# A change to a kernel

A Trainium2 kernel in raw Bass for eight cores. Each change is traced through the code before it is run; then its result is given, and at the end why.

## The inputs

From the reference program:

~~~python
kernel_name = 'mk_seq_preln_d1_jaxref_1024_6e5ddd'
def setup_inputs(seed: int = 0):
    np.random.seed(seed)
    _w = jnp.asarray
    def _L0_attn_setup():
        import jax, jax.numpy as jnp
        import numpy as np
        EMBED_DIM = 1024
        SEQ_LEN = 2048
        BATCH = 4
        TOPK = 32
        key = jax.random.key(seed)
        ks = jax.random.split(key, 9)
        E = EMBED_DIM
        w = lambda k: jax.random.normal(k, (E, E), dtype=jnp.float32) * 0.02
        return {'x': jax.random.normal(ks[0], (BATCH, SEQ_LEN, E), dtype=jnp.float32), 'Wq': w(ks[1]), 'bq': jnp.zeros((E,), jnp.float32), 'Wk': w(ks[2]), 'bk': jnp.zeros((E,), jnp.float32), 'Wv': w(ks[3]), 'bv': jnp.zeros((E,), jnp.float32), 'Wo': w(ks[4]), 'bo': jnp.zeros((E,), jnp.float32)}
    _L0_attn_in = _L0_attn_setup()
    def _L0_ffn_setup():
        import jax, jax.numpy as jnp
        import numpy as np
        HIDDEN = 1024
        INNER = 4096
        def _weight_quant(w):
            scale = 1.0 / jnp.clip(jnp.mean(jnp.abs(w)), 1e-05)
            wq = jnp.clip(jnp.round(w * scale), -1.0, 1.0) / scale
            return w + jax.lax.stop_gradient(wq - w)
        def _act_quant(x):
            scale = 127.0 / jnp.clip(jnp.max(jnp.abs(x), axis=-1, keepdims=True), 1e-05)
            xq = jnp.clip(jnp.round(x * scale), -128.0, 127.0) / scale
            return x + jax.lax.stop_gradient(xq - x)
        def _bitlinear(x, w):
            return jnp.einsum('bsi,oi->bso', _act_quant(x), _weight_quant(w))
        key = jax.random.key(seed)
        k0, k1, k2, k3 = jax.random.split(key, 4)
        x = jax.random.normal(k0, (4, 2048, HIDDEN), dtype=jnp.float32)
        w_gate = jax.random.normal(k1, (INNER, HIDDEN), dtype=jnp.float32) / np.sqrt(HIDDEN)
        w_up = jax.random.normal(k2, (INNER, HIDDEN), dtype=jnp.float32) / np.sqrt(HIDDEN)
        w_down = jax.random.normal(k3, (HIDDEN, INNER), dtype=jnp.float32) / np.sqrt(INNER)
        return {'x': x, 'w_gate': w_gate, 'w_up': w_up, 'w_down': w_down}
    _L0_ffn_in = _L0_ffn_setup()
    _d = {
        "L0_attn_x": _L0_attn_in["x"],
        "L0_attn_Wq": _L0_attn_in["Wq"],
        "L0_attn_bq": _L0_attn_in["bq"],
        "L0_attn_Wk": _L0_attn_in["Wk"],
        "L0_attn_bk": _L0_attn_in["bk"],
        "L0_attn_Wv": _L0_attn_in["Wv"],
        "L0_attn_bv": _L0_attn_in["bv"],
        "L0_attn_Wo": _L0_attn_in["Wo"],
        "L0_attn_bo": _L0_attn_in["bo"],
        "L0_ffn_w_gate": _L0_ffn_in["w_gate"],
        "L0_ffn_w_up": _L0_ffn_in["w_up"],
        "L0_ffn_w_down": _L0_ffn_in["w_down"],
    }
    _x0 = _d["L0_attn_x"]
    _d["L0_attn_x"] = jax.random.normal(jax.random.fold_in(jax.random.key(seed), 1), (8, 2048, 1024), dtype=_x0.dtype)
    del _x0
    return _d
~~~

## The kernel

This version passes the check below. Parts that the changes do not touch are left out, as marked.

~~~python
import itertools
import numpy as np
from contextlib import ExitStack
import concourse.bass as bass
import concourse.mybir as mybir
from concourse.bass_utils import run_bass_kernel_spmd
F32 = mybir.dt.float32
BF16 = mybir.dt.bfloat16
F8 = mybir.dt.float8e4
U8 = mybir.dt.uint8
ALU = mybir.AluOpType
AF = mybir.ActivationFunctionType
AX = mybir.AxisListType
S, E, INNER = 2048, 1024, 4096
NT = S // 128
NE = E // 128
# ... lines 17 to 24 left out
PASSES = [("A", i) for i in range(32)]
# ... lines 26 to 28 left out
N_PASS = len(PASSES)
# ... lines 30 to 36 left out
def _pe_order():
    o = [("x", t) for t in range(4)] + [("q", 0)] + [("x", t) for t in range(4, 8)] + [("q", 1)]
    o += [("x", t) for t in range(8, 16)] + [("s", 0), ("s", 1), ("s", 2)]
    o += [("w", i) for i in range(8)]
# ... lines 41 to 51 stand in the diff
    for kind, t in _pe_order():
        for part in range(parts.get(kind, 0)):
            use[kind, t, part] = n
            n += 1
    return use
# ... lines 57 to 63 stand in the diff
    with stack:
        _build(nc, stack)
    return nc
def _build(nc, big):
# ... lines 68 to 81 stand in the diff
        return big.enter_context(nc.semaphore(name))
    with ExitStack() as st:
        xn_fm = sbuf(st, "xn_fm", [128, NE, S], BF16)
        with ExitStack() as st2:
            Wv = sbuf(st2, "Wv", [128, NE, E], BF16)
            Wo = sbuf(st2, "Wo", [128, NE, E], BF16)
# ... lines 88 to 90 left out
    with ExitStack() as st:
        Wq = sbuf(st, "Wq", [128, NE, E], BF16)
# ... lines 93 to 97 left out
    stg = [sbuf(big, f"stg{i}", [128, 2048], F32) for i in range(3)]
    with ExitStack() as st:
        M_sb = sbuf(st, "M_sb", [128, NE, E], BF16)
    with ExitStack() as st:
        sbuf(st, "pt_hole", [128, 4096], U8)
        PT_m = [sbuf(st, f"PT_m{i}", [128, 16, 128], BF16) for i in range(2)]
    sg = [sbuf(big, f"sg{i}", [128, 512], F32) for i in range(2)]
    kq = [sbuf(big, f"kq{i}", [128, 2048], BF16) for i in range(3)]
    with ExitStack() as st:
# ... lines 107 to 113 stand in the diff
    with ExitStack() as st:
        sbuf(st, "brow_hole", [128, 12288], U8)
        brow = sbuf(st, "brow", [1, E], BF16)
    k_fm = [sbuf(big, f"k_fm{i}", [128, NI, 128], BF16) for i in range(4)]
    with ExitStack() as st:
        xs = [sbuf(st, f"xs{i}", [128, E], F32) for i in range(6)]
# ... lines 120 to 129 left out
    gt, ut = (gt0, gt1), (ut0, ut1)
    dt8 = [sbuf(big, f"dt{i}", [128, 8192], F8) for i in range(2)] + dt_hi
    f8o = [sbuf(big, f"f8o{i}", [128, 2048], F8) for i in range(2)] + f8x
# ... lines 133 to 139 left out
    bn1 = [sbuf(big, f"bn1{i}", [128, 12], F32) for i in range(2)]
    mv = sbuf(big, "mv", [128, NT, 2], F32)
    rstd = sbuf(big, "rstd", [128, NT], F32)
    rcol, rs, negm = (sbuf(big, n, [128, NT], F32) for n in ("rcol", "rs", "negm"))
# ... lines 144 to 156 left out
    def psum(st, name, shape, dt=F32):
        return st.enter_context(nc.psum_tensor(name, shape, dt))
    psA = [psum(big, f"psA{i}", [128, 1024]) for i in range(2)]
    psC0 = psum(big, "psC0", [128, 1024])
    with ExitStack() as st:
        psT = [psum(st, f"psT{i}", [128, 8, 128], BF16) for i in range(2)]
    psC1 = psum(big, "psC1", [128, 1024])
    psM = (psA[0], psA[1], psC0)
    psD = (psC0, psC1, psA[0], psA[1])
    d_wq = [sem(f"d_wq{i}") for i in range(4)]
# ... lines 167 to 174 stand in the diff
    d_gt = [sem(f"d_gt{i}") for i in range(2)]
    d_ut = [sem(f"d_ut{i}") for i in range(2)]
    d_dt = [sem(f"d_dt{i}") for i in range(4)]
    d_kt = [sem(f"d_kt{i}") for i in range(3)]
    d_x2l = [sem(f"d_x2l{i}") for i in range(2)]
    d_y = [sem(f"d_y{i}") for i in range(2)]
    v_one, v_bs, v_bn, g_const, g_ve, g_rstd, v_xn = (
        sem("v_one"), sem("v_bs"), sem("v_bn"), sem("g_const"), sem("g_ve"), sem("g_rstd"),
        sem("v_xn"))
    v_pb, p_m, a_m, p_c, a_c, p_r, a_r, p_pa, a_pa, p_brow, a_brow = (
        sem("v_pb"), sem("p_m"), sem("a_m"), sem("p_c"), sem("a_c"), sem("p_r"), sem("a_r"),
        sem("p_pa"), sem("a_pa"), sem("p_brow"), sem("a_brow"))
    p_t, a_t = sem("p_t"), sem("a_t")
    v_tk, v_neg, v_bm, v_msk, a_exp, p_av, v_rinv, v_x2 = (
        sem("v_tk"), sem("v_neg"), sem("v_bm"), sem("v_msk"), sem("a_exp"), sem("p_av"),
        sem("v_rinv"), sem("v_x2"))
    v_b2, v_mv2, g_ve2, g_rs2, g_nmr, a_cen, v_qa, v_qx, a_tx, v_xq = (
        sem("v_b2"), sem("v_mv2"), sem("g_ve2"), sem("g_rs2"), sem("g_nmr"), sem("a_cen"),
        sem("v_qa"), sem("v_qx"), sem("a_tx"), sem("v_xq"))
    a_ps, g_clip, g_q, v_ws, v_mn, v_mean = (sem("a_ps"), sem("g_clip"), sem("g_q"), sem("v_ws"),
                                             sem("v_mn"), sem("v_mean"))
    v_scl, p_g, p_u, a_sg, v_h, v_hm, v_hq, a_th, v_kq, p_dn, v_sd, v_y = (
        sem("v_scl"), sem("p_g"), sem("p_u"), sem("a_sg"), sem("v_h"), sem("v_hm"), sem("v_hq"),
        sem("a_th"), sem("v_kq"), sem("p_dn"), sem("v_sd"), sem("v_y"))
    with nc.Block() as blk:
        @blk.gpsimd
        def _(e):
# ... lines 202 to 210 stand in the diff
            e.dma_start(out=bkb[:], in_=bk_d[:, :]).then_inc(d_bias, 16)
            e.dma_start(out=bvb[:], in_=bv_d[:, :]).then_inc(d_bias, 16)
            def rstd1(t):
                e.wait_ge(v_bn, t + 1)
                e.tensor_scalar(out=rstd[:, t:t + 1], in0=mv[:, t, 1:2], scalar1=EPS, scalar2=None,
                                op0=ALU.add).then_inc(g_ve, 1)
# ... lines 217 to 219 left out
                e.tensor_tensor(out=rstd[:, t:t + 1], in0=rstd[:, t:t + 1], in1=mhalf[:],
                                op=ALU.pow).then_inc(g_rstd, 1)
# ... lines 222 to 236 stand in the diff
                                op0=ALU.add).then_inc(g_ve2, 1)
                e.wait_ge(g_ve2, t + 1)
                e.tensor_tensor(out=rstd[:, t:t + 1], in0=rstd[:, t:t + 1], in1=mhalf[:],
                                op=ALU.pow).then_inc(g_rs2, 1)
# ... lines 241 to 260 stand in the diff
                e.wait_ge(d_st[n % 3], 16 * (n // 3 + 1))
                e.wait_ge(v_mean, 1 + w // 2)
                e.tensor_scalar(out=stg[n % 3][:], in0=stg[n % 3][:], scalar1=wm[:, w:w + 1],
# ... lines 264 to 266 left out
                if k >= 4:
                    e.wait_ge(d_f8[k % 4], 16 * (k // 4))
                e.tensor_scalar(out=f8o[k % 4][:], in0=stg[n % 3][:], scalar1=ws8[:, w:w + 1],
# ... lines 270 to 363 stand in the diff
            x2_load(1)
            for c in range(NT):
# ... lines 366 to 373 left out
        def _(e):
            e.wait_ge(d_wk[1], 16)
            for t in range(NT):
                if t >= 6:
                    e.wait_ge(v_xn, t - 5)
                e.dma_start(out=xs[t % 6][:], in_=x_d[t * 128:(t + 1) * 128, :]
# ... lines 380 to 386 stand in the diff
                    e.wait_ge(a_ps, i + 1)
# ... lines 388 to 394 stand in the diff
                    e.wait_ge(v_kq, hh + 1)
# ... lines 396 to 409 stand in the diff
        @blk.tensor
        def _(e):
# ... lines 412 to 462 left out
            def trans_xq(t):
                e.wait_ge(v_xq, t + 1)
                ps = pst("r", t)
                for j in range(8):
                    mm = e.transpose(ps[:, j, :], xq[t % 2][:, j * 128:(j + 1) * 128], eye[:])
                mm.then_inc(p_t, 1)
            def qprime(t4):
                e.wait_ge(a_t, PST["x", 4 * t4 + 3, 0] + 1)
                for p in range(4):
                    ps = psa("q", t4, p)
                    for jj in range(2):
                        jt = 2 * p + jj
                        for ic in range(NE):
                            mm = e.matmul(ps[:, jj * 512:(jj + 1) * 512],
                                          M_sb[:, ic, jt * 128:(jt + 1) * 128],
                                          xn_fm[:, ic, t4 * 512:(t4 + 1) * 512],
                                          start=(ic == 0), stop=(ic == NE - 1))
                    mm.then_inc(p_pa, 1)
# ... lines 481 to 490 left out
            def scores(t):
                e.wait_ge(a_t, PST["x", 15, 0] + 1)
                e.wait_ge(a_pa, PSA["q", t // 4, 3] + 1)
                for hf in range(2):
                    ps = psa("s", t, hf)
                    for kk in range(2):
                        ks = hf * 1024 + kk * 512
                        for jc in range(NE):
                            mm = e.matmul(ps[:, kk * 512:(kk + 1) * 512], qx[:, t, jc, :],
                                          xn_fm[:, jc, ks:ks + 512],
                                          start=(jc == 0), stop=(jc == NE - 1))
                    mm.then_inc(p_pa, 1)
# ... lines 503 to 513 left out
            def mean_bcast(w):
                pst("m", w)
                e.wait_ge(v_ws, (7, 13)[w])
                b = 512 * (PST["m", w, 0] % 2)
                a, z = ((0, 2), (2, 3))[w]
                for p in range(3):
                    mm = e.matmul(psC1[:, b:b + z - a], ones[:], wsb[:, p, a:z], start=(p == 0),
                                  stop=(p == 2))
                mm.then_inc(p_t, 1)
# ... lines 523 to 585 left out
            scores(6)
            vprime(11, 16)
            scores(7)
            e.wait_ge(a_pa, PSA["v", 15, 0] + 1)
            attnv(0)
# ... lines 591 to 637 stand in the diff
                c = 4 * g + cc
                m = 4 * n + cc
                if cc == 0:
                    e.wait_ge(d_gt[i], 16 * (n // 2 + 1))
                    e.wait_ge(d_ut[i], 16 * (n // 2 + 1))
# ... lines 643 to 662 left out
            def down(g):
                for cc in range(4):
# ... lines 665 to 674 left out
                    elif cc == 0:
                        e.wait_ge(v_x2, NT)
                    elif cc == 1:
                        e.wait_ge(a_t, len(PST))
                    for oh in range(2):
                        for ic in range(NI):
                            if c == 0 and oh == 0 and ic % 8 == 0:
                                e.wait_ge(d_dt[ic // 8], 16)
# ... lines 683 to 689 left out
            trans_p(15)
# ... lines 691 to 704 stand in the diff
            for g in range(2, N_GRP):
# ... lines 706 to 711 left out
        def _(e):
# ... lines 713 to 729 left out
            def pt_out(t):
                if t >= 4:
                    e.wait_ge(p_av, t - 3)
                for hf in range(2):
                    n = PST["p", t, hf]
                    e.wait_ge(p_t, n + 1)
                    e.activation(out=PT[t][:, 8 * hf:8 * hf + 8, :], in_=psT[n % 2][:],
                                 func=AF.Copy, bias=0.0, scale=1.0).then_inc(a_t, 1)
            def xq_out(t):
                n = PST["r", t, 0]
                e.wait_ge(p_t, n + 1)
                e.activation(out=qx[:, t, :, :], in_=psT[n % 2][:], func=AF.Copy, bias=0.0, scale=1.0
                             ).then_inc(a_t, 1)
            def qprime(t4, pairs):
# ... lines 744 to 758 left out
            def scores(t):
# ... lines 760 to 770 left out
            def a_pass():
                i = next(a_no)
                n = PASS_NO["A", i]
                e.wait_ge(d_st[n % 3], 16 * (n // 3 + 1))
                e.activation(out=stg[n % 3][:], in_=stg[n % 3][:], func=AF.Abs, bias=0.0, scale=1.0,
                             accum_out=acc[:, i:i + 1]).then_inc(a_ps, 1)
            def mean_out(w):
                n = PST["m", w, 0]
                a, z = ((0, 2), (2, 3))[w]
                e.wait_ge(p_t, n + 1)
                e.activation(out=wm[:, a:z], in_=psC1[:, 512 * (n % 2):512 * (n % 2) + z - a],
                             func=AF.Copy, bias=0.0, scale=1.0 / (E * INNER)).then_inc(a_t, 1)
# ... lines 783 to 797 left out
            def softmax(t):
                e.wait_ge(v_msk, t + 1)
                e.activation(out=P_sb[t % 3][:], in_=P_sb[t % 3][:], func=AF.Exp,
                             bias=negm[:, t:t + 1], scale=1.0, accum_out=rs[:, t:t + 1]
                             ).then_inc(a_exp, 1)
            def ln2_center(t):
# ... lines 804 to 810 stand in the diff
                e.activation(out=cen[t % 2][:], in_=cen[t % 2][:], func=AF.Identity,
                             bias=m32c[:], scale=qs[:, t:t + 1]).then_inc(a_tx, 1)
            def gu_load(g, oc):
# ... lines 814 to 817 left out
                else:
                    e.wait_ge(v_msk, NT - 1 + oc)
# ... lines 820 to 829 stand in the diff
                e.wait_ge(p_g, m + 1)
# ... lines 831 to 853 left out
            scores(1)
            a_pass()
            scores(2)
            a_pass()
# ... lines 858 to 878 stand in the diff
            pt_out(0)
            softmax(1)
            pt_out(1)
# ... lines 882 to 887 stand in the diff
            vprime(5)
            softmax(2)
# ... lines 890 to 900 stand in the diff
            pt_out(3)
            vprime(10)
            a_pass()
            scores(6)
# ... lines 905 to 1001 stand in the diff
            gu_load(0, 1)
            softmax(15)
            pt_out(15)
# ... lines 1005 to 1019 stand in the diff
                if 33 <= m <= 36:
# ... lines 1021 to 1031 left out
        def _(e):
# ... lines 1033 to 1040 left out
            for t in range(NT):
                e.wait_ge(d_x[t % 6], 16 * (t // 6 + 1))
                e.bn_stats(out=bn1[t % 2][:, 0:6], in_=xs[t % 6][:, 0:512]).then_inc(v_bs, 1)
                e.bn_stats(out=bn1[t % 2][:, 6:12], in_=xs[t % 6][:, 512:1024]).then_inc(v_bs, 1)
                e.wait_ge(v_bs, 2 * t + 2)
                e.bn_aggr(out=mv[:, t, :], in_=bn1[t % 2][:]).then_inc(v_bn, 1)
# ... lines 1047 to 1055 left out
            e.tensor_scalar(out=pbb[:, 0:1], in0=pbp[:, 8:9], scalar1=SCALE_QK, scalar2=None,
                            op0=ALU.mult).then_inc(v_pb, 1)
            def top8(t, r):
# ... lines 1059 to 1069 left out
            def mask(t):
                e.wait_ge(v_tk, 7 * t + 7)
                e.tensor_scalar(out=negm[:, t:t + 1], in0=t8[:, 0:1], scalar1=-1.0, scalar2=None,
                                op0=ALU.mult).then_inc(v_neg, 1)
# ... lines 1074 to 1077 left out
                e.tensor_scalar(out=P_sb[t % 3][:], in0=S_sb[t % 3][:], scalar1=pbp[:, 9:10],
                                scalar2=NEG_BIG, op0=ALU.is_lt, op1=ALU.mult).then_inc(v_bm, 1)
                e.wait_ge(v_bm, t + 1)
                e.tensor_tensor(out=P_sb[t % 3][:], in0=P_sb[t % 3][:], in1=S_sb[t % 3][:], op=ALU.add
                                ).then_inc(v_msk, 1)
            def x2_sum(t):
                e.wait_ge(a_exp, t + 1)
# ... lines 1085 to 1100 stand in the diff
                e.wait_ge(a_cen, t + 1)
                e.reduce_max(out=qinvx[:, t:t + 1], in_=cen[t % 2][:], axis=AX.X,
                             apply_absolute_value=True).then_inc(v_qa, 1)
                e.wait_ge(v_qa, t + 1)
                e.tensor_scalar(out=qinvx[:, t:t + 1], in0=qinvx[:, t:t + 1], scalar1=1e-5,
                                scalar2=1.0 / 127.0, op0=ALU.max, op1=ALU.mult).then_inc(v_qx, 1)
                e.wait_ge(v_qx, 2 * t + 1)
                e.reciprocal(out=qs[:, t:t + 1], in_=qinvx[:, t:t + 1]).then_inc(v_qx, 1)
            def ln2_out(t):
                e.wait_ge(a_tx, t + 1)
                if t >= 2:
                    e.wait_ge(p_t, PST["r", t - 2, 0] + 1)
                e.tensor_scalar(out=xq[t % 2][:], in0=cen[t % 2][:], scalar1=M32, scalar2=None,
                                op0=ALU.subtract).then_inc(v_xq, 1)
            def mean_sum(w):
# ... lines 1116 to 1129 left out
            def mean_all(w):
# ... lines 1131 to 1135 left out
                e.tensor_scalar(out=wnm[:, a:z], in0=wm[:, a:z], scalar1=-1.0, scalar2=None,
                                op0=ALU.mult).then_inc(v_mn, 1)
                e.tensor_scalar(out=ws8[:, a:z], in0=wm[:, a:z], scalar1=1.0 / TSC, scalar2=None,
                                op0=ALU.mult).then_inc(v_mn, 1)
                e.wait_ge(v_mn, 3 * w + 3)
                e.reciprocal(out=ws8[:, a:z], in_=ws8[:, a:z]).then_inc(v_mean, 1)
            for s in range(7):
                for r in range(4):
# ... lines 1144 to 1149 stand in the diff
            top8(7, 3)
# ... lines 1151 to 1226 stand in the diff
            top8(15, 1)
            top8(15, 2)
            top8(15, 3)
            mask(15)
# ... lines 1231 to 1275 left out
            def y_out(g, cc):
# ... lines 1277 to 1279 left out
                e.tensor_scalar(out=scld[:, c:c + 1], in0=scld[:, c:c + 1], scalar1=wm[:, 2:3],
                                scalar2=None, op0=ALU.mult).then_inc(v_sd, 1)
# ... lines 1282 to 1284 left out
                e.scalar_tensor_tensor(out=x2l[c % 2][:], in0=psD[cc][:],
                                       scalar=scld[:, c:c + 1], in1=x2l[c % 2][:],
                                       op0=ALU.mult, op1=ALU.add).then_inc(v_y, 1)
# ... lines 1288 to 1292 left out
            x2_sum(15)
            for m in range(2, 64):
                g, oc, cc = m // 32, m % 32 // 4, m % 4
                if m == 32:
# ... lines 1297 to 1311 stand in the diff
                if 31 <= m <= 34:
# ... lines 1313 to 1338 left out
def kernel(L0_attn_x, L0_attn_Wq, L0_attn_bq, L0_attn_Wk, L0_attn_bk,
           L0_attn_Wv, L0_attn_bv, L0_attn_Wo, L0_attn_bo,
           L0_ffn_w_gate, L0_ffn_w_up, L0_ffn_w_down):
# ... lines 1342 to 1360 stand in the diff
    nc = build_core_program()
# ... lines 1362 to 1365 left out
~~~

## The check

Each version is built for the chip and then run in the instruction-level simulator with its race detector on. The run must end, and the outputs must be finite and agree with the reference within bounds. A version can fail by a data race, a semaphore race, a deadlock, NaN or inf, wrong values, a read of memory that it has not written, or a refusal by the build. The simulator fills memory that was never written with NaN and refuses most reads of bytes that still belong to an earlier tile.

## Change 1, to the kernel above

~~~diff
--- before.py
+++ after.py
@@ -41,11 +41,12 @@
     o += [("v", 0), ("v", 1), ("s", 3), ("p", 0), ("p", 1), ("v", 2), ("v", 3), ("v", 4), ("s", 4)]
     o += [("v", 5), ("v", 6), ("p", 2), ("v", 7), ("s", 5), ("v", 8), ("v", 9), ("p", 3), ("v", 10)]
     o += [("s", 6)] + [("v", t) for t in range(11, 16)] + [("s", 7)]
-    o += [("p", 4), ("p", 5), ("q", 2), ("s", 8), ("p", 6), ("s", 9), ("m", 0), ("p", 7), ("s", 10)]
-    o += [("r", 0), ("r", 1), ("p", 8), ("s", 11), ("p", 9), ("r", 2), ("r", 3), ("q", 3), ("s", 12)]
-    o += [("p", 10), ("r", 4), ("r", 5), ("s", 13), ("p", 11), ("r", 6), ("r", 7), ("s", 14)]
-    o += [("p", 12), ("s", 15), ("p", 13), ("p", 14), ("p", 15), ("r", 8), ("r", 9), ("r", 10)]
-    o += [("r", 11), ("m", 1)] + [("r", t) for t in range(12, 16)] + [("k", c) for c in range(4)]
+    o += [("p", 4), ("p", 5), ("m", 0), ("q", 2), ("s", 8), ("p", 6), ("s", 9), ("p", 7), ("s", 10)]
+    o += [("p", 8), ("s", 11), ("r", 0), ("p", 9), ("q", 3), ("s", 12), ("r", 1)]
+    o += [("p", 10), ("s", 13), ("r", 2), ("p", 11), ("s", 14), ("r", 3)]
+    o += [("p", 12), ("s", 15), ("p", 13), ("r", 4), ("p", 14), ("r", 5), ("p", 15)]
+    o += [("r", t) for t in range(6, 11)] + [("m", 1)] + [("r", t) for t in range(11, 16)]
+    o += [("k", c) for c in range(4)]
     return o
 def _bank_uses(parts):
     n, use = 0, {}
@@ -57,7 +58,9 @@
 PSA = _bank_uses({"q": 4, "s": 2, "w": 1, "v": 1})
 PST = _bank_uses({"x": 1, "p": 2, "r": 1, "m": 1, "k": 4})
 N_PSA = len(PSA)
-N_LN2A = 8
+N_LN2A = 6
+def ln2_slot(t):
+    return (0, t) if t < N_LN2A else ((t - N_LN2A) % 3, (t - N_LN2A) // 3 + (0 if (t - N_LN2A) % 3 else N_LN2A))
 def build_core_program():
     nc = bass.Bass("TRN2", target_bir_lowering=False)
     stack = ExitStack()
@@ -68,14 +71,14 @@
     def din(name, shape):
         return nc.dram_tensor(name, shape, F32, kind="ExternalInput").ap()
     x_d = din("x", [S, E])
-    wq_d, wk_d, wv_d, wo_d = (din(n, [128, NE, E]) for n in ("wq_r", "wk_r", "wv_r", "wo_r"))
-    ffn_d = (din("wg_r", [128, 16, 2048]), din("wu_r", [128, 16, 2048]), din("wd_r", [128, 16, 2048]))
+    wq_d, wk_d, wv_d, wo_d = (din(n, [4, 128, 2, E]) for n in ("wq_r", "wk_r", "wv_r", "wo_r"))
+    ffn_d = tuple(din(n, [16, 128, 2048]) for n in ("wg_r", "wu_r", "wd_r"))
     bq_d, bk_d, bv_d = (din(n, [128, NE]) for n in ("bq_r", "bk_r", "bv_r"))
     bo_d = din("bo_r", [1, E])
     eye_d = din("eye", [128, 128])
     y_d = nc.dram_tensor("y", [S, E], F32, kind="ExternalOutput").ap()
     scr_x2 = nc.dram_tensor("scr_x2", [S, E], F32, kind="Internal").ap()
-    scr_t = [nc.dram_tensor("scr_t" + n, [128, 16, 2048], F8, kind="Internal").ap() for n in "gud"]
+    scr_t = [nc.dram_tensor("scr_t" + n, [16, 128, 2048], F8, kind="Internal").ap() for n in "gud"]
     def sbuf(st, name, shape, dt):
         return st.enter_context(nc.sbuf_tensor(name, shape, dt))
     def sem(name):
@@ -107,7 +110,8 @@
         Wk = sbuf(st, "Wk", [128, NE, E], BF16)
         Wp = sbuf(st, "Wp", [128, NE, E], BF16)
     with ExitStack() as st:
-        x2r = [sbuf(st, f"x2r{i}", [128, E], F32) for i in range(3)]
+        x2r = [sbuf(st, f"x2r{i}", [128, E], F32) for i in range(2)]
+        xd = [sbuf(st, "xd", [128, E], F32)] + x2r
         cen = [sbuf(st, f"cen{i}", [128, E], F32) for i in range(2)]
         xq = [sbuf(st, f"xq{i}", [128, E], BF16) for i in range(2)]
         PT_r = [sbuf(st, f"PT_r{i}", [128, 16, 128], BF16) for i in range(2)]
@@ -167,8 +171,8 @@
     d_wk = [sem(f"d_wk{i}") for i in range(4)]
     d_wvo, d_bias, d_bo = sem("d_wvo"), sem("d_bias"), sem("d_bo")
     d_x = [sem(f"d_x{i}") for i in range(6)]
-    d_xr = [sem(f"d_xr{i}") for i in range(3)]
-    d_x2s = [sem(f"d_x2s{i}") for i in range(3)]
+    d_xr = [sem(f"d_xr{i}") for i in range(2)]
+    d_x2s = [sem(f"d_x2s{i}") for i in range(2)]
     d_st = [sem(f"d_st{i}") for i in range(3)]
     d_xd = [sem(f"d_xd{i}") for i in range(3)]
     d_f8 = [sem(f"d_f8{i}") for i in range(4)]
@@ -202,9 +206,9 @@
             e.memset(mhalf[:], -0.5).then_inc(g_const, 1)
             e.memset(m32c[:], M32).then_inc(g_const, 1)
             for i in range(4):
-                e.dma_start(out=Wq[:, 2 * i:2 * i + 2, :], in_=wq_d[:, 2 * i:2 * i + 2, :]
+                e.dma_start(out=Wq[:, 2 * i:2 * i + 2, :], in_=wq_d[i]
                             ).then_inc(d_wq[i], 16)
-                e.dma_start(out=Wk[:, 2 * i:2 * i + 2, :], in_=wk_d[:, 2 * i:2 * i + 2, :]
+                e.dma_start(out=Wk[:, 2 * i:2 * i + 2, :], in_=wk_d[i]
                             ).then_inc(d_wk[i], 16)
             e.dma_start(out=eye[:], in_=eye_d[:, :]).then_inc(d_bias, 16)
             e.dma_start(out=bqb[:], in_=bq_d[:, :]).then_inc(d_bias, 16)
@@ -222,15 +226,11 @@
             for t in range(12):
                 rstd1(t)
             for i in range(4):
-                e.dma_start(out=Wv[:, 2 * i:2 * i + 2, :], in_=wv_d[:, 2 * i:2 * i + 2, :]
+                e.dma_start(out=Wv[:, 2 * i:2 * i + 2, :], in_=wv_d[i]
                             ).then_inc(d_wvo, 16)
-                e.dma_start(out=Wo[:, 2 * i:2 * i + 2, :], in_=wo_d[:, 2 * i:2 * i + 2, :]
+                e.dma_start(out=Wo[:, 2 * i:2 * i + 2, :], in_=wo_d[i]
                             ).then_inc(d_wvo, 16)
                 rstd1(12 + i)
-            def x2_store(t):
-                e.wait_ge(v_x2, t + 1)
-                e.dma_start(out=scr_x2[t * 128:(t + 1) * 128, :], in_=x2r[t % 3][:]
-                            ).then_inc(d_x2s[t % 3], 16)
             def rstd_2(t):
                 e.wait_ge(v_mv2, t + 1)
                 e.tensor_scalar(out=rstd[:, t:t + 1], in0=mv[:, t, 1:2], scalar1=EPS, scalar2=None,
@@ -241,20 +241,6 @@
                 e.wait_ge(g_rs2, t + 1)
                 e.tensor_scalar(out=mv[:, t, 0:1], in0=mv[:, t, 0:1], scalar1=rstd[:, t:t + 1],
                                 scalar2=-1.0, op0=ALU.mult, op1=ALU.mult).then_inc(g_nmr, 1)
-            def xr_load(t):
-                if t >= 3:
-                    e.wait_ge(d_x2s[t % 3], 16 * (t // 3))
-                if 3 <= t < N_LN2A + 3:
-                    e.wait_ge(a_cen, t - 2)
-                e.dma_start(out=x2r[t % 3][:], in_=x_d[t * 128:(t + 1) * 128, :]
-                            ).then_inc(d_xr[t % 3], 16)
-            def xd_load(t):
-                if t < N_LN2A + 3:
-                    e.wait_ge(d_x2s[t % 3], 16 * (6 if t % 3 == 0 else 5))
-                else:
-                    e.wait_ge(a_cen, t - 2)
-                e.dma_start(out=x2r[t % 3][:], in_=scr_x2[t * 128:(t + 1) * 128, :]
-                            ).then_inc(d_xd[t % 3], 16)
             def b_pass(k):
                 n = PASS_NO["B", k]
                 w = chunk_of("B", k)[0]
@@ -270,94 +256,41 @@
                                 scalar2=None, op0=ALU.mult, saturate=False).then_inc(g_q, 1)
             e.wait_ge(p_c, 1)
             e.dma_start(out=brow[:], in_=bo_d[:, :]).then_inc(d_bo, 16)
-            for t in range(3):
-                xr_load(t)
-            x2_store(0)
-            x2_store(1)
             rstd_2(0)
+            for k in range(0, 4):
+                b_pass(k)
             rstd_2(1)
-            x2_store(2)
-            xr_load(3)
-            xr_load(4)
-            x2_store(3)
+            for k in range(4, 8):
+                b_pass(k)
             rstd_2(2)
-            for k in range(0, 2):
+            for k in range(8, 12):
                 b_pass(k)
-            xr_load(5)
-            x2_store(4)
             rstd_2(3)
-            xr_load(6)
-            for k in range(2, 4):
-                b_pass(k)
-            x2_store(5)
-            x2_store(6)
-            for k in range(4, 6):
+            for k in range(12, 17):
                 b_pass(k)
             rstd_2(4)
-            xr_load(7)
-            for k in range(6, 9):
+            for k in range(17, 22):
                 b_pass(k)
-            x2_store(7)
             rstd_2(5)
-            xr_load(8)
-            for k in range(9, 11):
+            for k in range(22, 32):
                 b_pass(k)
-            rstd_2(6)
-            xr_load(9)
-            for k in range(11, 13):
+            for t in range(N_LN2A, NT):
+                rstd_2(t)
+            for k in range(32, 48):
                 b_pass(k)
-            x2_store(8)
-            rstd_2(7)
-            for k in range(13, 16):
-                b_pass(k)
-            xr_load(10)
-            x2_store(9)
-            xr_load(11)
-            xr_load(12)
-            for k in range(16, 18):
-                b_pass(k)
-            x2_store(10)
-            for k in range(18, 20):
-                b_pass(k)
-            xr_load(13)
-            x2_store(11)
-            xr_load(14)
-            for k in range(20, 22):
-                b_pass(k)
-            x2_store(12)
-            xr_load(15)
-            for k in range(22, 26):
-                b_pass(k)
-            x2_store(13)
-            for k in range(26, 30):
-                b_pass(k)
-            x2_store(14)
-            xd_load(8)
-            xd_load(10)
-            for k in range(30, 32):
-                b_pass(k)
-            x2_store(15)
-            xd_load(9)
-            for t in range(8, NT):
-                rstd_2(t)
-                if t + 3 < NT:
-                    xd_load(t + 3)
-                if t >= 14:
-                    for k in range(32 + 8 * (t - 14), 40 + 8 * (t - 14)):
-                        b_pass(k)
             for i in range(4):
                 for j in range(4):
                     e.wait_ge(d_f8[j], 16 * (9 if i == 0 else 12))
                 if i >= 1:
                     e.wait_ge(g_q, 48)
-                e.dma_start(out=dt8[i][:], in_=scr_t[2][:, 4 * i:4 * i + 4, :].rearrange(
-                    "p a x -> p (a x)")).then_inc(d_dt[i], 16)
+                e.dma_start(out=dt8[i][:].rearrange("p (a x) -> p a x", a=4), in_=scr_t[2][4 * i:4 * i + 4].rearrange("a p x -> p a x")
+                            ).then_inc(d_dt[i], 16)
             def x2_load(c):
                 if c >= 2:
                     e.wait_ge(d_y[c % 2], 16 * (c // 2))
                 else:
-                    for i in range(3):
-                        e.wait_ge(d_x2s[i], 16 * (6 if i == 0 else 5))
+                    for i in range(2):
+                        e.wait_ge(d_x2s[i], 16 * 8)
                 e.dma_start(out=x2l[c % 2][:], in_=scr_x2[c * 128:(c + 1) * 128, :]
                             ).then_inc(d_x2l[c % 2], 16)
             x2_load(0)
@@ -380,7 +313,7 @@
                             ).then_inc(d_x[t % 6], 16)
             def stage_load(n):
                 w, j = chunk_of(*PASSES[n])
-                e.dma_start(out=stg[n % 3][:], in_=ffn_d[w][:, j, :]).then_inc(d_st[n % 3], 16)
+                e.dma_start(out=stg[n % 3][:], in_=ffn_d[w][j]).then_inc(d_st[n % 3], 16)
             def pass_out(n):
                 kind, i = PASSES[n]
                 if kind == "A":
@@ -388,7 +321,7 @@
                 else:
                     w, j = chunk_of(kind, i)
                     e.wait_ge(g_q, i + 1)
-                    e.dma_start(out=scr_t[w][:, j, :], in_=f8o[i % 4][:]).then_inc(d_f8[i % 4], 16)
+                    e.dma_start(out=scr_t[w][j], in_=f8o[i % 4][:]).then_inc(d_f8[i % 4], 16)
             def k_trans(g, cc):
                 for hf in range(2):
                     hh = 2 * (4 * g + cc) + hf
@@ -396,14 +329,98 @@
                     e.wait_ge(p_dn, 4 * (g - 1) + cc + 1)
                     e.dma_start_transpose(out=k_fm[cc][:, 16 * hf:16 * hf + 16, :], in_=kq[hh % 3][:]
                                           ).then_inc(d_kt[hh % 3], 16)
+            def x2_store(t):
+                e.wait_ge(v_x2, t + 1)
+                e.dma_start(out=scr_x2[t * 128:(t + 1) * 128, :], in_=x2r[t % 2][:]
+                            ).then_inc(d_x2s[t % 2], 16)
+            def xr_load(t):
+                if t >= 2:
+                    e.wait_ge(d_x2s[t % 2], 16 * (t // 2))
+                e.dma_start(out=x2r[t % 2][:], in_=x_d[t * 128:(t + 1) * 128, :]
+                            ).then_inc(d_xr[t % 2], 16)
+            def xd_load(t):
+                i = ln2_slot(t)[0]
+                e.wait_ge(d_x2s[t % 2], 16 * (t // 2 + 1))
+                if t < N_LN2A + 1:
+                    if t >= 1:
+                        e.wait_ge(a_cen, t)
+                elif t < N_LN2A + 3:
+                    e.wait_ge(d_x2s[i - 1], 16 * 8)
+                else:
+                    e.wait_ge(a_cen, t - 2)
+                e.dma_start(out=xd[i][:], in_=scr_x2[t * 128:(t + 1) * 128, :]).then_inc(d_xd[i], 16)
+            def stage(a, z):
+                for n in range(a, z):
+                    if n >= 3:
+                        pass_out(n - 3)
+                    if n < N_PASS:
+                        stage_load(n)
             e.wait_ge(p_c, 1)
-            for n in range(3):
-                stage_load(n)
-            for n in range(3, N_PASS):
-                pass_out(n - 3)
-                stage_load(n)
-            for n in range(N_PASS - 3, N_PASS):
-                pass_out(n)
+            xr_load(0)
+            xr_load(1)
+            stage(0, 33)
+            x2_store(0)
+            xr_load(2)
+            stage(33, 35)
+            x2_store(1)
+            xd_load(0)
+            xr_load(3)
+            stage(35, 37)
+            x2_store(2)
+            xr_load(4)
+            stage(37, 40)
+            x2_store(3)
+            xr_load(5)
+            xd_load(1)
+            stage(40, 43)
+            x2_store(4)
+            xr_load(6)
+            stage(43, 46)
+            x2_store(5)
+            xr_load(7)
+            xd_load(2)
+            stage(46, 49)
+            x2_store(6)
+            xr_load(8)
+            stage(49, 53)
+            x2_store(7)
+            xr_load(9)
+            xd_load(3)
+            stage(53, 60)
+            x2_store(8)
+            xr_load(10)
+            stage(60, 62)
+            x2_store(9)
+            xr_load(11)
+            xd_load(4)
+            stage(62, 67)
+            x2_store(10)
+            xr_load(12)
+            stage(67, 69)
+            x2_store(11)
+            xr_load(13)
+            xd_load(5)
+            stage(69, 73)
+            x2_store(12)
+            xr_load(14)
+            stage(73, 77)
+            x2_store(13)
+            xr_load(15)
+            stage(77, 80)
+            x2_store(14)
+            x2_store(15)
+            xd_load(6)
+            xd_load(7)
+            xd_load(8)
+            xd_load(9)
+            stage(80, 83)
+            xd_load(10)
+            xd_load(11)
+            xd_load(12)
+            xd_load(13)
+            xd_load(14)
+            xd_load(15)
+            stage(83, 99)
             for g in range(1, N_GRP):
                 for cc in range(4):
                     k_trans(g, cc)
@@ -591,47 +608,45 @@
             trans_p(4)
             attnv(1)
             trans_p(5)
+            mean_bcast(0)
             qprime(2)
             scores(8)
             attnv(2)
             trans_p(6)
             scores(9)
-            mean_bcast(0)
             attnv(3)
             trans_p(7)
             attnv(4)
             scores(10)
-            trans_xq(0)
-            trans_xq(1)
             attnv(5)
             attnv(6)
             trans_p(8)
             scores(11)
+            trans_xq(0)
             attnv(7)
             trans_p(9)
-            trans_xq(2)
-            trans_xq(3)
             qprime(3)
             scores(12)
+            trans_xq(1)
             attnv(8)
             trans_p(10)
-            trans_xq(4)
-            trans_xq(5)
             attnv(9)
             scores(13)
+            trans_xq(2)
             attnv(10)
             trans_p(11)
-            trans_xq(6)
-            trans_xq(7)
             attnv(11)
             scores(14)
+            trans_xq(3)
             trans_p(12)
             attnv(12)
             scores(15)
             trans_p(13)
             attnv(13)
+            trans_xq(4)
             trans_p(14)
             attnv(14)
+            trans_xq(5)
             def gateup(g, oc, cc):
                 n = 8 * g + oc
                 i = oc % 2
@@ -691,14 +706,12 @@
             attnv(15)
             for m in range(2, 32):
                 gateup(0, m // 4, m % 4)
-                if m % 3 == 2 and m >= 11:
-                    trans_xq(8 + (m - 11) // 3)
-                if m == 21:
+                if m >= 8 and m % 5 in (0, 3):
+                    trans_xq(6 + (m - 8) // 5 * 2 + (m - 8) % 5 // 2)
+                if m == 19:
                     mean_bcast(1)
             for m in range(32):
                 gateup(1, m // 4, m % 4)
-                if m == 0:
-                    trans_xq(15)
                 if 1 <= m <= 4:
                     for q in range(4):
                         trans_k(m - 1, q)
@@ -804,7 +817,7 @@
                 e.wait_ge(g_nmr, t + 1)
                 if t >= 2:
                     e.wait_ge(v_xq, t - 1)
-                e.activation(out=cen[t % 2][:], in_=x2r[t % 3][:], func=AF.Identity,
+                e.activation(out=cen[t % 2][:], in_=xd[ln2_slot(t)[0]][:], func=AF.Identity,
                              bias=mv[:, t, 0:1], scale=rstd[:, t:t + 1]).then_inc(a_cen, 1)
             def ln2_round(t):
                 e.wait_ge(v_qx, 2 * t + 2)
@@ -820,10 +833,12 @@
                 if g == 0:
                     for j in range(4):
                         e.wait_ge(d_f8[j], 16 * (oc + 1))
-                e.dma_start(out=gt[i][:].bitcast(U8), in_=scr_t[0][:, 2 * oc:2 * oc + 2, :].rearrange(
-                    "p a x -> p (a x)").bitcast(U8)).then_inc(d_gt[i], 16)
-                e.dma_start(out=ut[i][:].bitcast(U8), in_=scr_t[1][:, 2 * oc:2 * oc + 2, :].rearrange(
-                    "p a x -> p (a x)").bitcast(U8)).then_inc(d_ut[i], 16)
+                e.dma_start(out=gt[i][:].rearrange("p (a x) -> p a x", a=2).bitcast(U8),
+                            in_=scr_t[0][2 * oc:2 * oc + 2].rearrange("a p x -> p a x").bitcast(U8)
+                            ).then_inc(d_gt[i], 16)
+                e.dma_start(out=ut[i][:].rearrange("p (a x) -> p a x", a=2).bitcast(U8),
+                            in_=scr_t[1][2 * oc:2 * oc + 2].rearrange("a p x -> p a x").bitcast(U8)
+                            ).then_inc(d_ut[i], 16)
             def silu(g, oc, cc):
                 c = 4 * g + cc
                 m = 32 * g + 4 * oc + cc
@@ -858,21 +873,25 @@
             wprime(0)
             a_pass()
             wprime(1)
+            a_pass()
             wprime(2)
             a_pass()
             wprime(3)
+            a_pass()
             wprime(4)
+            softmax(0)
             a_pass()
             wprime(5)
-            softmax(0)
+            a_pass()
             wprime(6)
             a_pass()
             wprime(7)
+            a_pass()
             e.wait_ge(p_brow, 1)
             e.activation(out=brow[0:1, :], in_=psC0[0:1, :], func=AF.Copy, bias=0.0, scale=1.0
                          ).then_inc(a_brow, 1)
-            a_pass()
             vprime(0)
+            a_pass()
             vprime(1)
             a_pass()
             scores(3)
@@ -882,6 +901,7 @@
             vprime(2)
             a_pass()
             vprime(3)
+            a_pass()
             vprime(4)
             a_pass()
             scores(4)
@@ -890,11 +910,13 @@
             a_pass()
             vprime(6)
             pt_out(2)
+            a_pass()
             vprime(7)
             a_pass()
             scores(5)
             a_pass()
             vprime(8)
+            a_pass()
             vprime(9)
             softmax(3)
             a_pass()
@@ -905,97 +927,86 @@
             vprime(11)
             a_pass()
             vprime(12)
+            a_pass()
             softmax(4)
             vprime(13)
             a_pass()
             vprime(14)
+            a_pass()
             vprime(15)
             a_pass()
             scores(7)
+            a_pass()
             a_pass()
             pt_out(4)
             softmax(5)
             a_pass()
             pt_out(5)
             a_pass()
-            a_pass()
+            mean_out(0)
             qprime(2, range(2))
-            a_pass()
-            a_pass()
+            softmax(6)
             qprime(2, range(2, 4))
-            a_pass()
             scores(8)
-            a_pass()
-            softmax(6)
-            a_pass()
-            a_pass()
-            a_pass()
+            pt_out(6)
             softmax(7)
+            scores(9)
+            a_pass()
             ln2_center(0)
-            pt_out(6)
-            a_pass()
-            ln2_center(1)
-            scores(9)
-            ln2_round(0)
-            a_pass()
-            mean_out(0)
             pt_out(7)
             softmax(8)
+            a_pass()
+            ln2_round(0)
+            scores(10)
+            ln2_center(1)
+            a_pass()
+            pt_out(8)
+            softmax(9)
+            scores(11)
+            a_pass()
             ln2_round(1)
+            xq_out(0)
+            pt_out(9)
+            a_pass()
             ln2_center(2)
-            scores(10)
-            a_pass()
-            xq_out(0)
+            qprime(3, range(2))
+            softmax(10)
+            qprime(3, range(2, 4))
+            a_pass()
+            scores(12)
+            ln2_round(2)
             xq_out(1)
+            pt_out(10)
+            a_pass()
+            softmax(11)
             ln2_center(3)
-            ln2_round(2)
-            softmax(9)
-            pt_out(8)
+            scores(13)
+            a_pass()
             ln2_round(3)
-            scores(11)
-            a_pass()
+            xq_out(2)
+            pt_out(11)
+            a_pass()
+            softmax(12)
             ln2_center(4)
-            a_pass()
-            pt_out(9)
-            xq_out(2)
+            scores(14)
+            a_pass()
+            ln2_round(4)
             xq_out(3)
-            ln2_round(4)
-            softmax(10)
+            pt_out(12)
+            a_pass()
+            a_pass()
+            scores(15)
+            softmax(13)
+            pt_out(13)
             ln2_center(5)
             a_pass()
-            qprime(3, range(2))
-            ln2_center(6)
-            qprime(3, range(2, 4))
-            scores(12)
-            a_pass()
             ln2_round(5)
-            pt_out(10)
-            ln2_round(6)
-            softmax(11)
             xq_out(4)
-            xq_out(5)
-            ln2_center(7)
-            a_pass()
-            scores(13)
-            pt_out(11)
-            a_pass()
-            ln2_round(7)
-            softmax(12)
-            xq_out(6)
-            xq_out(7)
-            a_pass()
-            scores(14)
-            a_pass()
-            pt_out(12)
-            softmax(13)
-            a_pass()
-            scores(15)
-            pt_out(13)
             a_pass()
             gu_load(0, 0)
             softmax(14)
             pt_out(14)
-            a_pass()
+            xq_out(5)
             a_pass()
             silu(0, 0, 0)
             silu(0, 0, 1)
@@ -1005,15 +1016,15 @@
             for m in range(2, 64):
                 g, oc, cc = m // 32, m % 32 // 4, m % 4
                 silu(g, oc, cc)
-                if m >= 7 and m % 3 == 1 and m <= 28:
-                    ln2_center(8 + (m - 7) // 3)
-                if m >= 9 and m % 3 == 0 and m <= 30:
-                    ln2_round(8 + (m - 9) // 3)
-                if m >= 12 and m % 3 == 0 and m <= 33:
-                    xq_out(8 + (m - 12) // 3)
-                if m in (2, 4, 6):
+                if 3 <= m < 28 and m % 5 in (0, 3):
+                    ln2_center(6 + (m - 3) // 5 * 2 + (m - 3) % 5 // 2)
+                if 5 <= m < 30 and m % 5 in (0, 2):
+                    ln2_round(6 + (m - 5) // 5 * 2 + (m - 5) % 5 // 2)
+                if 8 <= m < 33 and m % 5 in (0, 3):
+                    xq_out(6 + (m - 8) // 5 * 2 + (m - 8) % 5 // 2)
+                if m == 2:
                     a_pass()
-                if m == 22:
+                if m == 20:
                     mean_out(1)
                 if 30 <= m <= 33:
                     h_round(0, m - 30)
@@ -1085,16 +1096,15 @@
                 e.reciprocal(out=rs[:, t:t + 1], in_=rs[:, t:t + 1]).then_inc(v_rinv, 1)
                 e.wait_ge(v_rinv, t + 1)
                 e.wait_ge(p_av, t + 1)
-                e.wait_ge(d_xr[t % 3], 16 * (t // 3 + 1))
-                e.scalar_tensor_tensor(out=x2r[t % 3][:], in0=psC0[:], scalar=rs[:, t:t + 1],
-                                       in1=x2r[t % 3][:], op0=ALU.mult, op1=ALU.add
+                e.wait_ge(d_xr[t % 2], 16 * (t // 2 + 1))
+                e.scalar_tensor_tensor(out=x2r[t % 2][:], in0=psC0[:], scalar=rs[:, t:t + 1],
+                                       in1=x2r[t % 2][:], op0=ALU.mult, op1=ALU.add
                                        ).then_inc(v_x2, 1)
             def ln2_stats(t):
-                e.wait_ge(v_x2, t + 1)
-                if t >= N_LN2A:
-                    e.wait_ge(d_xd[t % 3], 16 * ((t - N_LN2A) // 3 + 1))
-                e.bn_stats(out=bn1[t % 2][:, 0:6], in_=x2r[t % 3][:, 0:512]).then_inc(v_b2, 1)
-                e.bn_stats(out=bn1[t % 2][:, 6:12], in_=x2r[t % 3][:, 512:1024]).then_inc(v_b2, 1)
+                i, use = ln2_slot(t)
+                e.wait_ge(d_xd[i], 16 * (use + 1))
+                e.bn_stats(out=bn1[t % 2][:, 0:6], in_=xd[i][:, 0:512]).then_inc(v_b2, 1)
+                e.bn_stats(out=bn1[t % 2][:, 6:12], in_=xd[i][:, 512:1024]).then_inc(v_b2, 1)
                 e.wait_ge(v_b2, 2 * t + 2)
                 e.bn_aggr(out=mv[:, t, :], in_=bn1[t % 2][:]).then_inc(v_mv2, 1)
             def ln2_scale(t):
@@ -1144,6 +1154,7 @@
                     top8(s, r)
                 mask(s)
             top8(7, 0)
+            mean_sum(0)
             top8(7, 1)
             x2_sum(0)
             top8(7, 2)
@@ -1151,76 +1162,69 @@
             x2_sum(1)
             mask(7)
             top8(8, 0)
+            mean_all(0)
+            top8(8, 1)
             ln2_stats(0)
-            top8(8, 1)
+            top8(8, 2)
+            x2_sum(2)
+            top8(8, 3)
+            mask(8)
+            top8(9, 0)
+            ln2_scale(0)
+            x2_sum(3)
+            top8(9, 1)
+            top8(9, 2)
             ln2_stats(1)
-            x2_sum(2)
-            top8(8, 2)
-            ln2_scale(0)
-            mean_sum(0)
-            top8(8, 3)
-            ln2_scale(1)
-            mask(8)
-            ln2_out(0)
-            top8(9, 0)
-            x2_sum(3)
-            ln2_stats(2)
-            top8(9, 1)
-            ln2_out(1)
-            mean_all(0)
-            top8(9, 2)
-            ln2_scale(2)
             x2_sum(4)
             top8(9, 3)
-            ln2_stats(3)
+            ln2_out(0)
             mask(9)
             top8(10, 0)
             x2_sum(5)
-            ln2_scale(3)
+            ln2_scale(1)
             top8(10, 1)
-            ln2_out(2)
             x2_sum(6)
             top8(10, 2)
-            ln2_stats(4)
+            ln2_stats(2)
             top8(10, 3)
-            ln2_out(3)
+            ln2_out(1)
             mask(10)
-            ln2_scale(4)
             top8(11, 0)
             x2_sum(7)
-            ln2_stats(5)
+            ln2_scale(2)
             top8(11, 1)
-            ln2_out(4)
             top8(11, 2)
-            ln2_stats(6)
-            ln2_scale(5)
+            ln2_stats(3)
             top8(11, 3)
+            ln2_out(2)
             mask(11)
-            ln2_scale(6)
             top8(12, 0)
             x2_sum(8)
-            ln2_out(5)
+            ln2_scale(3)
             top8(12, 1)
-            ln2_stats(7)
+            x2_sum(9)
             top8(12, 2)
-            x2_sum(9)
+            ln2_stats(4)
             top8(12, 3)
-            ln2_scale(7)
+            ln2_out(3)
             mask(12)
             top8(13, 0)
-            ln2_out(6)
             x2_sum(10)
+            ln2_scale(4)
             top8(13, 1)
-            ln2_out(7)
+            x2_sum(11)
             top8(13, 2)
-            x2_sum(11)
+            ln2_stats(5)
             top8(13, 3)
+            ln2_out(4)
             mask(13)
             top8(14, 0)
+            ln2_scale(5)
             top8(14, 1)
             x2_sum(12)
             top8(14, 2)
             top8(14, 3)
+            ln2_out(5)
             mask(14)
             top8(15, 0)
             x2_sum(13)
@@ -1297,15 +1301,15 @@
                     scales(1)
                     e.wait_ge(v_scl, 4)
                 gate_times_up(g, oc, cc)
-                if m >= 6 and m % 3 == 0 and m <= 27:
-                    ln2_stats(8 + (m - 6) // 3)
-                if m >= 8 and m % 3 == 2 and m <= 29:
-                    ln2_scale(8 + (m - 8) // 3)
-                if m >= 10 and m % 3 == 1 and m <= 31:
-                    ln2_out(8 + (m - 10) // 3)
-                if m == 20:
+                if 2 <= m < 27 and m % 5 in (2, 4):
+                    ln2_stats(6 + (m - 2) // 5 * 2 + (m - 2) % 5 // 2)
+                if 4 <= m < 29 and m % 5 in (1, 4):
+                    ln2_scale(6 + (m - 4) // 5 * 2 + (m - 4) % 5 // 2)
+                if 7 <= m < 32 and m % 5 in (2, 4):
+                    ln2_out(6 + (m - 7) // 5 * 2 + (m - 7) % 5 // 2)
+                if m == 17:
                     mean_sum(1)
-                if m == 23:
+                if m == 21:
                     mean_all(1)
                 if 28 <= m <= 31:
                     h_scale(0, m - 28)
@@ -1342,19 +1346,19 @@
     def f32(a):
         return np.ascontiguousarray(np.asarray(a, dtype=np.float32))
     def rows(w):
-        return f32(f32(w).reshape(NE, 128, -1).transpose(1, 0, 2))
+        return f32(f32(w).reshape(4, 2, 128, -1).transpose(0, 2, 1, 3))
     def cols(b):
         return f32(f32(b).reshape(NE, 128).T)
     def ffn_in(w):
-        a = f32(w).reshape(8, 512, 8, 128)
-        return f32(a.transpose(3, 0, 2, 1).reshape(128, 16, 2048))
+        a = f32(w).reshape(8, 512, 2, 4, 128)
+        return f32(a.transpose(0, 2, 4, 3, 1).reshape(16, 128, 2048))
     x = f32(L0_attn_x)
     wd = f32(L0_ffn_w_down).reshape(E, NI, 128)
     wt = {
         "wq_r": rows(L0_attn_Wq), "wk_r": rows(L0_attn_Wk), "wv_r": rows(L0_attn_Wv),
         "wo_r": rows(f32(L0_attn_Wo).T),
         "wg_r": ffn_in(L0_ffn_w_gate), "wu_r": ffn_in(L0_ffn_w_up),
-        "wd_r": f32(wd.transpose(2, 1, 0).reshape(128, 16, 2048)),
+        "wd_r": f32(wd.reshape(E, 16, 2, 128).transpose(1, 3, 2, 0).reshape(16, 128, 2048)),
         "bq_r": cols(L0_attn_bq), "bk_r": cols(L0_attn_bk), "bv_r": cols(L0_attn_bv),
         "bo_r": f32(L0_attn_bo).reshape(1, E), "eye": np.eye(128, dtype=np.float32),
     }
~~~

### Trace

1. Hunks in order.
- `_pe_order`: moves `("m", 0)` to just after `("p", 5)` and spreads the `r` entries, which renumbers PST.
- `N_LN2A` becomes 6 and `ln2_slot` is added.
- DRAM layouts of the weights, `ffn_d` and `scr_t`.
- `x2r` goes from 3 buffers to 2, plus `xd`; `d_xr` and `d_x2s` shrink to 2.
- gpsimd: loads and stores leave, and `b_pass` is regrouped.
- sync: gains `x2_store`, `xr_load`, `xd_load` and `stage`.
- tensor: moves `mean_bcast(0)` and `trans_xq`.
- scalar: moves `a_pass`, `mean_out`, `ln2_*` and `xq_out`.
- vector: `mean_sum(0)` moves to after `top8(7, 0)`, and LN2 reads `xd`.
- host: new layouts.

2. Layouts. Old `ffn_in` put chunk 2·oc+a, partition p, at ic = 4a..4a+3 by 512 outputs. New `reshape(8, 512, 2, 4, 128)` with `transpose(0, 2, 4, 3, 1)` gives [oc, a, p, i4, o], the same bytes per chunk. `wd.reshape(E, 16, 2, 128).transpose(1, 3, 2, 0)` gives [j, p, pair, e], also equal. `rows` gives `[4, 128, 2, E]`, matching `Wq[:, 2*i:2*i+2, :]`. The rearranged SBUF views keep partitions in dim 0, as the Trainium skill requires of DMA operands.

3. Space. `xd` plus two `x2r` buffers take the 12 KiB that three `x2r` took, so `cen` onward does not move.

4. Slots. `ln2_slot`: t=0..5 give (0, t); t=6 gives (0, 6), t=7 (1, 0), t=8 (2, 0), t=9 (0, 7), t=15 (0, 9). Is slot 0 overwritten early? `xd_load(t)` for 1≤t≤6 waits `a_cen` ≥ t, so centre t-1 has read it. For t=7, 8 `d_x2s[i - 1]` ≥ 128 means that buffer's eight stores have landed. From t=9 on, `a_cen` ≥ t-2 covers centre t-3. The DRAM read is covered by `d_x2s[t % 2]` ≥ 16·(t//2+1). `xr_load(t)` waits for the store of t-2. No overwrite remains.

5. Late loops. Tensor: m=8, 10, 13, 15, ..., 30 give r 6..15, with `mean_bcast(1)` at m=19 between r10 (18) and r11 (20). That matches `_pe_order`. Scalar: at m=20 `xq_out(11)` is issued before `mean_out(1)`, while PST puts m1 before r11. Can r12 overwrite m1's bank before `mean_out(1)` has read it? `trans_xq(12)` waits `v_xq` ≥ 13, from vector's `ln2_out(12)` at m=22, after `gate_times_up(22)`, which consumes `silu(22)`. ScalarE is strict FIFO, and `mean_out(1)` precedes that silu. `mean_all(1)` follows `gate_times_up(21)` in the same way. The inversion does no harm.

6. Counting `a_pass`. From `vprime(11)` to `silu(0, 0, 0)` the old code has 29 and the new has 24. Earlier hunks add a net 7 (four after wprime 1, 3, 5, 7; minus one after brow; plus one each after vprime 0, 3, 6, 8). The loop goes from three to one. 7 - 5 - 2 = 0, so the total is unchanged. It is 48: three weights of 16 chunks.

7. Which pass is the 32nd? After `mean_out(0)` the new code has 15 passes before the silus and one at m=2, 16 in all. So 32 precede it, and the 32nd is the `a_pass` between `pt_out(5)` and `mean_out(0)`. The old order agrees: 13 + 3 = 16 followed the old `mean_out(0)`.

8. What does the moved `mean_sum(0)` need? Its body is left out, but `mean_bcast(0)` feeds `wm[:, 0:2]`, the means of gate and up, from it. The sum must cover `acc` columns 0..31, so it cannot finish before `a_ps` reaches 32. New vector order: `top8(7, 0)`, `mean_sum(0)`, `top8(7, 1)`, `x2_sum(0)`.

9. What must happen before the 32nd `a_pass`? On ScalarE it follows `pt_out(5)`, which waits `p_t` ≥ PST["p", 5, hf]+1. TensorE order is `attnv(0)`, `trans_p(4)`, `attnv(1)`, `trans_p(5)`. So `attnv(1)` must issue first.

10. Can `attnv(1)` issue before `x2_sum(0)`? `x2_sum(t)` reads `in0=psC0[:]` for every t, so there is one accumulator, all 1024 columns of it. `attnv`'s body is left out; but a version free of races must hold `attnv(1)` until `x2_sum(0)` has read psC0, that is until `v_x2` ≥ 1. TensorE issues in order, so `trans_p(5)` waits behind it.

11. The chain closes. VectorE stands in `mean_sum(0)` for `a_ps` = 32. ScalarE, at 31, stands in `pt_out(5)` for `trans_p(5)`. TensorE stands at `attnv(1)` for `x2_sum(0)`, which is queued behind `mean_sum(0)` on VectorE. Does another engine break it? `v_x2` comes only from `x2_sum`, and `a_ps` only from `a_pass`. The old order had `x2_sum(0)`, `x2_sum(1)` and `x2_sum(2)` ahead of `mean_sum(0)`, so it had no such cycle.

12. Remaining places. Sync's `stage(0, 33)` needs 30 passes out, which is met by then. The pass interleave and the aliasing of `f8x` are in left-out lines; the regrouped `b_pass` calls still wait `v_mean`. No `b_pass` is reached before the stall.

13. Weighing. The layouts, the slots and the m=20 inversion hold. The cycle of three engines does not depend on timing: each waits on a later instruction of another in-order queue. It rests on two waits in unseen lines, each of which the printed data flow forces. The forecast is a deadlock around tile 5, before any output is written.

Verdict before the run: it deadlocks (chance of passing: 6 in 100).

### Result

The version deadlocked.

~~~text
DeadlockException: Deadlock detected!
simulate(): machine quiescent with 5 timeline(s) still parked — deadlock:
  Core 0: DVE waits for ACT, ACT waits for PE, PE waits for DVE.
  Core 0: DVE is stuck at I-9035 (EventSemaphore, just before kernel.py:1129): a_ps (Sem184) is 31 and must be >= 32. ACT I-7864 (Activation, kernel.py:788) would add 1, but comes 6 instructions after I-7858, where ACT is stuck; 16 more instructions would add to it.
  Core 0: ACT is stuck at I-7858 (EventSemaphore, just before kernel.py:749): p_av (Sem171) is 1 and must be >= 2. PE I-2685 (Matmult, kernel.py:554) would add 1, but comes 32 instructions after I-2653, where PE is stuck; 14 more instructions would add to it.
  Core 0: PE is stuck at I-2653 (EventSemaphore, just before kernel.py:554): v_x2 (Sem173) is 0 and must be >= 1. DVE I-9057 (TensorScalarPtr, kernel.py:1100) would add 1, but comes 22 instructions after I-9035, where DVE is stuck; 15 more instructions would add to it.
  Core 0: SP is stuck at I-701 (EventSemaphore, just before kernel.py:334): v_x2 (Sem173) is 0 and must be >= 1. DVE I-9057 (TensorScalarPtr, kernel.py:1100) would add 1, but comes 22 instructions after I-9035, where DVE is stuck; 15 more instructions would add to it.
  Core 0: PL is stuck at I-135 (EventSemaphore, just before kernel.py:236): v_mv2 (Sem175) is 0 and must be >= 1. DVE I-9097 (BNStatsAggregate, kernel.py:1109) would add 1, but comes 62 instructions after I-9035, where DVE is stuck; 15 more instructions would add to it.
~~~

## Trying a fix

Steps 8 to 11 found it: a_ps 31 of 32 stops DVE, p_av 1 of 2 ACT in pt_out(5), v_x2 0 of 1 PE. mean_sum(0) must follow x2_sum(0). Similarly, SP outputs 59 passes before xd_load(4), but ACT and Pool can supply only 41 + 17; rstd_2(5) likely repeats it.

~~~diff
--- before.py
+++ after.py
@@ -267,11 +267,11 @@
                 b_pass(k)
             rstd_2(3)
-            for k in range(12, 17):
+            for k in range(12, 18):
                 b_pass(k)
             rstd_2(4)
-            for k in range(17, 22):
+            for k in range(18, 23):
                 b_pass(k)
             rstd_2(5)
-            for k in range(22, 32):
+            for k in range(23, 32):
                 b_pass(k)
             for t in range(N_LN2A, NT):
@@ -1155,7 +1155,7 @@
                 mask(s)
             top8(7, 0)
-            mean_sum(0)
             top8(7, 1)
             x2_sum(0)
+            mean_sum(0)
             top8(7, 2)
             top8(7, 3)
~~~

x2_sum(0) releases attnv(1), pt_out(5) and the 32nd a_pass before mean_sum(0) waits. One more b_pass ahead of rstd_2(4) makes 41 + 18 = 59, so stage(60, 62) can end. For xd_load(5), 66 outputs are needed: 43 A and 23 B if the unseen order is two B per A. The total of 48 b_pass calls is unchanged. The unseen order and buffer aliasing remain the risk. Chance of passing: 77 in 100.

The patched version passed the check.

The run confirms that the patched version ends with good values; it was not run on a chip. The patch cures the cycle and keeps the change. No hunk ran alone. The new end of range for `rstd_2(5)` rests on the left-out order of `PASSES`. Two B per A alone does not fix the split of 43 and 23: if the A comes first in each group of three, the 66 passes are 44 A and 22 B, and the lists before the patch hold that many ahead of `ln2_center(5)` and `rstd_2(5)`. So the run does not show that this second place needed a change. Each of `rstd_2(4)` and `rstd_2(5)` now waits behind one more `b_pass`; moving `xd_load(4)` ahead of `stage(60, 62)` is another possible place.

## Why change 1 failed

The rule comes from the code: each engine runs its list in order, so a wait whose count depends on an instruction queued behind it never ends. Before the change, `x2_sum(0)` to `x2_sum(2)` stood ahead of `mean_sum(0)`.

The same rule holds between SP and Pool, for a fault that the first stall hid. `xd_load(4)` stands behind `pass_out(58)`. Ahead of `ln2_center(4)` ACT has nine `a_pass` calls beyond the first 32, and ahead of `rstd_2(4)` Pool had 17 `b_pass` calls. Both engines then need what `xd_load(4)` brings, one pass short of the 59. The old kernel issued its `xr_load` and `x2_store` calls from Pool, so they did not stand between SP's passes.

This second fault is counted from printed lines; no run stopped at it.

A chip would hang too, since the waits are real semaphore waits in the program.

The trace in hindsight. The forecast was right, and steps 8 to 11 decided it.

Step 9 names a wait that is real but is not the one that parks ACT: "`pt_out(5)`, which waits `p_t`". For t ≥ 4 its first wait is `p_av` ≥ t - 3 = 2.

Step 11, "stands in `pt_out(5)` for `trans_p(5)`", is false: ACT waits for `attnv(1)`'s count. The cycle of engines is the same.

The recount of 29, 24, 7 and 48 holds. The two waits inferred from left-out lines are both in the message.

Step 12 asked only what is reached before the stall, so it did not count the passes that the new SP order demands before `xd_load(4)`. Step 5's m=20 order is unchanged in the patched version, which passed.

To carry over. When a step that waits for a count from another engine is moved earlier in an in-order list, follow what that engine needs for its last count and check that none of it comes from instructions now queued behind the wait. Where loads are woven into a stream of passes, count the passes demanded before each load against those that can run without it.
